# A change to a kernel

A Trainium2 kernel in Tile. Each change is traced through the code before it is run; then its result is given, and at the end why.

## The inputs

The reference program's inputs, by name, type and shape:

~~~text
x: float32 [2, 128, 64, 64]
L0_conv_embed_w: float32 [128, 128]
L0_conv_embed_b: float32 [128]
L0_conv_outc_w: float32 [128, 128]
L0_conv_outc_b: float32 [128]
L0_conv_ln_g: float32 [2, 128]
L0_conv_ln_b: float32 [2, 128]
L0_conv_in_w: float32 [2, 512, 128]
L0_conv_conv_w: float32 [2, 256, 1, 4]
L0_conv_conv_b: float32 [2, 256]
L0_conv_xproj_w: float32 [2, 40, 256]
L0_conv_dtproj_w: float32 [2, 256, 8]
L0_conv_dtproj_b: float32 [2, 256]
L0_conv_A_log: float32 [2, 256, 16]
L0_conv_ssm_D: float32 [2, 256]
L0_conv_mout_w: float32 [2, 128, 256]
L0_conv_ffn_w1: float32 [2, 512, 128]
L0_conv_ffn_b1: float32 [2, 512]
L0_conv_ffn_w2: float32 [2, 128, 512]
L0_conv_ffn_b2: float32 [2, 128]
L1_conv_Wq: float32 [128, 128, 3, 3]
L1_conv_bq: float32 [128]
L1_conv_Wk: float32 [128, 128, 3, 3]
L1_conv_bk: float32 [128]
L1_conv_Wv: float32 [128, 128, 3, 3]
L1_conv_bv: float32 [128]
L1_conv_Wo: float32 [128, 128, 1, 1]
L1_conv_bo: float32 [128]
L2_conv_wq: float32 [128, 128]
L2_conv_bq: float32 [128]
L2_conv_wk: float32 [128, 128]
L2_conv_bk: float32 [128]
L2_conv_wv: float32 [128, 128]
L2_conv_bv: float32 [128]
L2_conv_gamma: float32 [1]
L3_conv_conv_w: float32 [4, 128, 128, 3, 3]
L3_conv_conv_b: float32 [4, 128]
L3_conv_attn_in_w: float32 [384, 128]
L3_conv_attn_in_b: float32 [384]
L3_conv_attn_out_w: float32 [128, 128]
L3_conv_attn_out_b: float32 [128]
L3_conv_ln_g: float32 [128]
L3_conv_ln_b: float32 [128]
L3_conv_fus_w: float32 [128, 512]
L3_conv_fus_b: float32 [128]
~~~

## The kernel

This version passes the check below. Parts that the changes do not touch are left out, as marked.

~~~python
from contextlib import ExitStack
import concourse.bass as bass
from concourse import mybir
from concourse._compat import with_exitstack
F32 = mybir.dt.float32
AF = mybir.ActivationFunctionType
ALU = mybir.AluOpType
AX = mybir.AxisListType
PSUM = bass.MemoryType.PSUM
ACT = mybir.EngineType.Activation
B, C, H, W = 2, 128, 64, 64
N = H * W
P = 128
CH = 512
NCH = N // CH
RPC = CH // W
NL = 2
DS = 16
DI = 2 * C
NJ = DI // P
R = (C + 15) // 16
NX = R + 2 * DS
KC = 4
NH = 8
HD = C // NH
SCALES = (1, 2, 4, 8)
NS = len(SCALES)
LN_EPS = 1e-5
EXP_LN_SET = "natural_log_exp_and_others"
K_ID, K_CM, K_HS, K_VS, K_ONE = 0, 128, 256, 512, 528
NK = 656
_VEC = [("embed_b", 1), ("outc_b", 1)]
# ... lines 33 to 41 left out
VEC, NV = {}, 0
# ... lines 43 to 46 left out
NWL = 1872
WL_Z, WL_XP, WL_MO, WL_W1, WL_W2 = (i - DI for i in (WL_IN + DI, WL_XP, WL_MO, WL_W1, WL_W2))
WS_O, WS_Q, WS_K, WS_V, WS_IN, WS_OUT, WS_FUS = 0, 128, 256, 384, 512, 896, 1024
NWA = WS_IN
WS_IN, WS_OUT, WS_FUS = (i - NWA for i in (WS_IN, WS_OUT, WS_FUS))
NWS = 1536
@with_exitstack
def tile_conv_seq(ctx: ExitStack, tc, x, consts, vecs, wemb, wlay, wconv, wdt, wqkv, wsmall, wms, out):
    nc = tc.nc
    kp = ctx.enter_context(tc.tile_pool(name="const", bufs=1))
    kc = kp.tile([P, NK], F32, name="kc")
    vec = kp.tile([P, NV], F32, name="vec")
    xt = kp.tile([P, B, H + 2, W + 2], F32, name="xt")
    nc.sync.dma_start(kc, consts)
    nc.sync.dma_start(vec, vecs)
    def xv(b, c):
        return xt[:, b, 1 + c * RPC : 1 + (c + 1) * RPC, 1 : W + 1]
    def rows(ap):
        return ap.rearrange("p (h w) -> p h w", w=W)
    for b in range(B):
        nc.gpsimd.memset(xt[:, b, 0, :], 0.0)
        nc.gpsimd.memset(xt[:, b, H + 1, :], 0.0)
        nc.gpsimd.memset(xt[:, b, 1 : H + 1, 0:1], 0.0)
        nc.gpsimd.memset(xt[:, b, 1 : H + 1, W + 1 : W + 2], 0.0)
    def load_x(b, c):
        nc.sync.dma_start(xv(b, c), x[b, :, c * RPC : (c + 1) * RPC, :])
    ud = ctx.enter_context(tc.tile_pool(name="ufold", bufs=1, space=bass.MemoryType.DRAM))
    ufold = [ud.tile([P, 18, C], F32, name=f"ufold{k}") for k in range(3)]
    dkept = [ud.tile([P, 6, 18 * 16], F32, name=f"dkept{k}") for k in range(4)]
# ... lines 76 to 78 left out
    def v1(name, i=0):
        return vec[:, VEC[name] + i : VEC[name] + i + 1]
    def pick(row, k, m=P):
        return ident[:k, row : row + 1].to_broadcast([k, m])
    layers, scans = ctx.enter_context(ExitStack()), ctx.enter_context(ExitStack())
    with tc.manual_schedule(), ExitStack() as s:
        wp = layers.enter_context(tc.tile_pool(name="l0w", bufs=1))
        spl = layers.enter_context(tc.tile_pool(name="l0t", bufs=1))
        mm = layers.enter_context(tc.tile_pool(name="l0mm", bufs=2, space=PSUM))
        yp = layers.enter_context(tc.tile_pool(name="l0y", bufs=1, space=PSUM))
        sp = scans.enter_context(tc.tile_pool(name="l0s", bufs=1, side="right"))
        bc = scans.enter_context(tc.tile_pool(name="l0bc", bufs=1, space=PSUM, side="right"))
        dap = scans.enter_context(tc.tile_pool(name="l0da", bufs=4, space=PSUM, side="right"))
        dp = s.enter_context(tc.tile_pool(name="l0d", bufs=2, space=bass.MemoryType.DRAM))
        we = wp.tile([P, 2, C], F32, name="we")
        nc.sync.dma_start(we, wemb)
        sel = wp.tile([P, 32], F32, name="sel")
        nc.vector.tensor_reduce(sel, ident.rearrange("p (q m) -> p m q", q=4), AX.X, ALU.add)
        fsel = wp.tile([P, 4, 4, 32], F32, name="fsel")
        for g in range(4):
            nc.vector.tensor_copy(fsel[:, g], ident[:, 32 * g : 32 * g + 32].unsqueeze(1).to_broadcast([P, 4, 32]))
        def four(g):
            return fsel[:, g].rearrange("p q d -> p (q d)")
# ... lines 102 to 104 left out
        def load_layer(l):
            cw = sp.tile([P, KC + 1, DI], F32, name="cw", tag="h", bufs=5)
            nc.sync.dma_start(cw[:, KC, :], wlay[l][:, :DI])
            nc.sync.dma_start(cw[:, :KC, :].rearrange("p k d -> p (k d)"), wconv[l : l + 1, :].to_broadcast([P, KC * DI]))
            cws.append(cw)
            w = wp.tile([P, NWL - DI], F32, name=f"wl{l}")
            nc.sync.dma_start(w, wlay[l][:, DI:])
            d = wp.tile([R, DI], F32, name=f"wd{l}")
            nc.sync.dma_start(d, wdt[l])
            wl.append(w), wd.append(d)
        def prepare(l):
            an = wp.tile([P, NJ * DS], F32, name=f"an{l}")
            nc.scalar.activation(an, vec[:, VEC[f"A_log{l}"] : VEC[f"A_log{l}"] + NJ * DS], AF.Exp)
            nc.vector.tensor_scalar(an, an, -1.0, None, ALU.mult)
            a = wp.tile([P, NJ, 4, 4], F32, name=f"am{l}")
            for g in range(4):
                pa = mm.tile([P, NJ, DS], F32, name="pa", tag="mm")
# ... lines 122 to 125 left out
            u, cw = wp.tile([P, KC, DI], F32, name=f"wu{l}"), cws[l]
# ... lines 127 to 130 left out
        def load_rest():
            for which in range(3):
                raw = sp.tile([P, 3, 3, C], F32, name="raw", tag="h", bufs=5)
                nc.sync.dma_start(raw.rearrange("p y x c -> p (y x) c"), wqkv[:, which])
                raws.append(raw)
            for c in range(NCH):
                load_x(1, c)
# ... lines 138 to 143 left out
        def fold(which):
            g = [raws[which][:, :, k, :] for k in range(3)]
            lo, hi = (sp.tile([P, 3, 3, C], F32, name=n, tag="h", bufs=5) for n in ("ulo", "uhi"))
# ... lines 147 to 160 left out
        NI, NST, NSL = len(items), 8, 32
        st = [{} for _ in items]
        carries = {}
        prev_xn = [None]
        def has(i):
            return 0 <= i < NI
        def vl(name, i, k=0):
            return v1(f"{name}{items[i][1]}", k)
        def tv(i):
            b, _, c = items[i]
            return xv(b, c)
        def mmt(name, p=P):
            return mm.tile([p, CH], F32, name=name, tag="mm")
        def embed(i):
            if items[i][1] == 0:
                st[i]["pe"] = mmt("pe")
                nc.tensor.matmul(st[i]["pe"], lhsT=we[:, 0, :], rhs=tv(i), start=True, stop=True)
        def embed_out(i):
            if items[i][1] == 0:
                nc.scalar.activation(tv(i), rows(st[i].pop("pe")), AF.Identity, bias=v1("embed_b"))
        def ln_centre(w, k, i):
            pc = w["pc", k] = mmt("pc")
            nc.tensor.matmul(pc, lhsT=cm, rhs=tv(i), start=True, stop=True)
        def ln_square(w, k, i):
            if "sq" not in w:
                w["sq"] = spl.tile([P, 2, CH], F32, name="sq", tag="sq")
                w["cen"] = spl.tile([P, 2, CH], F32, name="cen", tag="cen")
            pc = w.pop(("pc", k))
            nc.scalar.activation(w["sq"][:, k, :], pc, AF.Square)
            nc.scalar.copy(w["cen"][:, k, :], pc)
        def ln_var(w, n):
            var = w["var"] = mmt("var", 2)
            for k in range(n):
                at = K_VS + 8 - k
                nc.tensor.matmul(var[:n], lhsT=kc[:, at : at + n], rhs=w["sq"][:, k, :], start=(k == 0), stop=(k == n - 1))
        def ln_eps(w, n):
            w["ve"] = spl.tile([2, CH], F32, name="ve", tag="ve")
            nc.scalar.activation(w["ve"][:n], w.pop("var")[:n], AF.Identity, bias=eps[:n])
        def ln_rs(w, n):
            w["rs"] = spl.tile([2, CH], F32, name="rs", tag="rs")
            nc.scalar.activation(w["rs"][:n], w["ve"][:n], AF.Ln)
            nc.scalar.activation(w["rs"][:n], w["rs"][:n], AF.Exp, scale=-0.5)
            w["nt"] = spl.tile([2, CH], F32, name="nt", tag="nt")
            nc.scalar.activation(w["nt"][:n], w["rs"][:n], AF.Square)
        def ln_newton(w, n):
            nt = w["nt"][:n]
            nc.gpsimd.tensor_tensor(nt, nt, w["ve"][:n], ALU.mult)
            nc.scalar.activation(nt, nt, AF.Identity, bias=c15[:n], scale=-0.5)
        def ln_step(w, n):
            rs = w["rs"][:n]
            nc.gpsimd.tensor_tensor(rs, rs, w["nt"][:n], ALU.mult)
        def ln_spread(w, k, n):
            w["pr", k] = mmt("pr")
            nc.tensor.matmul(w["pr", k], lhsT=pick(k, n), rhs=w["rs"][:n], start=True, stop=True)
        def ln_scale(w, k, i):
            cen = w["cen"][:, k, :]
            nc.vector.scalar_tensor_tensor(cen, cen, vl("ln_g", i), w.pop(("pr", k)), ALU.mult, ALU.mult)
        def ln_shift(w, k, i, second):
            if second:
                dst = st[i]["x2"] = spl.tile([P, CH], F32, name="x2", tag="x2")
            else:
                xn = st[i]["xn"] = sp.tile([P, KC - 1 + CH], F32, name="xn", tag="xn", bufs=2)
                if items[i][2] == 0:
                    nc.gpsimd.memset(xn[:, : KC - 1], 0.0)
                else:
                    nc.gpsimd.tensor_copy(xn[:, : KC - 1], prev_xn[0][:, CH : CH + KC - 1])
                prev_xn[0] = xn
                dst = xn[:, KC - 1 :]
            nc.scalar.activation(dst, w["cen"][:, k, :], AF.Identity, bias=vl("ln_b", i))
        def pu_taps(i, j, ks):
            w = st[i]
            if ks[0] == 0:
                if j == 0:
                    w["u"] = sp.tile([P, NJ, CH], F32, name="u", tag="u", bufs=3)
                w["pu"] = mmt("pu")
            for k in ks:
                nc.tensor.matmul(
                    w["pu"], lhsT=wu[items[i][1]][:, k, j * P : (j + 1) * P], rhs=w["xn"][:, k : k + CH],
                    start=(k == 0), stop=(k == KC - 1),
                )
        def pu_out(i, j):
            nc.scalar.activation(st[i]["u"][:, j, :], st[i].pop("pu"), AF.Identity, bias=vl("conv_b", i, j))
        def pz_mm(i, j):
            if j == 0:
                st[i]["z"] = spl.tile([P, NJ, CH], F32, name="z", tag="z", bufs=2)
            at = WL_Z + j * P
            st[i]["pz"] = mmt("pz")
            nc.tensor.matmul(st[i]["pz"], lhsT=wl[items[i][1]][:, at : at + P], rhs=st[i]["xn"][:, KC - 1 :], start=True, stop=True)
        def pz_out(i, j):
            nc.scalar.copy(st[i]["z"][:, j, :], st[i].pop("pz"))
        def silu(i, n):
            for o in [st[k][key] for k, key in ((n, "u"), (i, "z")) if has(k)]:
                nc.scalar.activation(o, o, AF.Silu)
            nc.scalar.preload_act_table_set(EXP_LN_SET)
        def xproj(i):
            w = st[i]
            pd = w["pd"] = mmt("pd", NX)
            for j in range(NJ):
                at = WL_XP + j * NX
                nc.tensor.matmul(pd, lhsT=wl[items[i][1]][:, at : at + NX], rhs=w["u"][:, j, :], start=(j == 0), stop=(j == NJ - 1))
        def xproj_out(i):
            st[i]["dbl"] = sp.tile([NX, CH], F32, name="dbl", tag="dbl")
            nc.scalar.copy(st[i]["dbl"], st[i].pop("pd"))
        def spread_bc(i, k):
            if k == 0:
                st[i]["dr"] = dp.tile([2 * DS, CH], F32, name="dr", tag="dr")
                nc.sync.dma_start(st[i]["dr"], st[i]["dbl"][R:])
            dr = st[i]["dr"]
            o = st[i]["bc", k] = sp.tile([P, 4, CH], F32, name=("bb", "cb")[k], tag=("bb", "cb")[k], bufs=2)
            for q in range(4):
                src = dr[k * DS + 4 * q : k * DS + 4 * q + 4, :].rearrange("(o m) f -> o (m f)", o=1)
                nc.sync.dma_start(o[32 * q : 32 * q + 32].rearrange("p m f -> p (m f)"), src.to_broadcast([32, 4 * CH]))
        def dtproj(i, j):
            st[i]["pt", j] = mmt("pt")
            nc.tensor.matmul(st[i]["pt", j], lhsT=wd[items[i][1]][:, j * P : (j + 1) * P], rhs=st[i]["dbl"][:R], start=True, stop=True)
        def soft_plus(i):
            w = st[i]
            w["dt"] = sp.tile([P, NJ, CH], F32, name="dt", tag="dt", bufs=2)
            for j in range(NJ):
                nc.scalar.activation(w["dt"][:, j, :], w.pop(("pt", j)), AF.Softplus, bias=vl("dt_b", i, j))
            nc.scalar.preload_act_table_set(EXP_LN_SET)
        def dt_end(i):
            w = st[i]
            w["dtu"] = sp.tile([P, NJ, CH], F32, name="dtu", tag="dtu", bufs=2)
            nc.gpsimd.tensor_tensor(w["dtu"], w["dt"], w["u"], ALU.mult)
        def spread_dt(g):
            i, s_ = divmod(g, NST)
            o = st[i]["dtb", s_] = sp.tile([P, CH], F32, name="dtb", tag="dtb", bufs=4)
            k = 32 * (s_ % 4)
            for q in range(4):
                nc.sync.dma_start(o[32 * q : 32 * q + 32, :], st[i]["dt"][k : k + 32, s_ // 4, :])
        def spread_dtu(g):
            i, s_ = divmod(g, NST)
            pdu = st[i]["pdu", s_] = bc.tile([P, CH], F32, name="pdu", tag="bc")
            nc.tensor.matmul(pdu, lhsT=four(s_ % 4), rhs=st[i]["dtu"][:, s_ // 4, :], start=True, stop=True)
        def times_b(g):
            i, s_ = divmod(g, NST)
            h = st[i]["h", s_] = sp.tile([P, 4, CH], F32, name="h", tag="h", bufs=5)
            pdu = st[i].pop(("pdu", s_))
            nc.vector.tensor_tensor(h, st[i]["bc", 0], pdu.unsqueeze(1).to_broadcast([P, 4, CH]), ALU.mult)
        def decay(t):
            g, m = divmod(t, 4)
            i, s_ = divmod(g, NST)
            j, gg = divmod(s_, 4)
            da = st[i]["da", s_, m] = dap.tile([P, CH], F32, name="da", tag="da")
            nc.scalar.activation(da, st[i]["dtb", s_], AF.Exp, scale=am[items[i][1]][:, j, gg, m : m + 1])
        def scan(t):
# ... lines 308 to 311 left out
            if (b, l) not in carries:
                carries[b, l] = sp.tile([P, NJ, 4, 4], F32, name="carry", tag="carry", bufs=2)
                nc.gpsimd.memset(carries[b, l], 0.0)
            h, da = st[i]["h", s_], st[i].pop(("da", s_, m))
            nc.vector.tensor_tensor_scan(h[:, m, :], da, h[:, m, :], carries[b, l][:, j, gg, m : m + 1], ALU.mult, ALU.add)
            if m == 3:
                nc.gpsimd.tensor_copy(carries[b, l][:, j, gg, :].unsqueeze(2), h[:, :, CH - 1 : CH])
                nc.gpsimd.tensor_tensor(h, h, st[i]["bc", 1], ALU.mult)
        def y_pair(g):
            i, s_ = divmod(g, NST)
            j, gg = divmod(s_, 4)
            if gg == 0:
                st[i]["py", j] = yp.tile([P, CH], F32, name="py", tag="y")
# ... lines 325 to 332 left out
        def y_out(i, j):
            u = st[i]["u"][:, j, :]
            nc.vector.scalar_tensor_tensor(u, u, vl("ssm_D", i, j), st[i].pop(("py", j)), ALU.mult, ALU.add)
        def gate(i):
            nc.gpsimd.tensor_tensor(st[i]["z"], st[i]["z"], st[i]["u"], ALU.mult)
        def mix_out(i):
            po = st[i]["po"] = mmt("po")
            for j in range(NJ):
                at = WL_MO + j * P
                nc.tensor.matmul(po, lhsT=wl[items[i][1]][:, at : at + P], rhs=st[i]["z"][:, j, :], start=(j == 0), stop=False)
            nc.tensor.matmul(po, lhsT=ident, rhs=tv(i), start=False, stop=True)
        def mix_add(i):
            nc.scalar.copy(tv(i), rows(st[i].pop("po")))
        def ffn_up(i, f):
            w = st[i]
            if f == 0:
                if i == NI - 1:
                    w["hid"] = spa.tile([P, 4, CH], F32, name="hid", tag="sc", bufs=3)
                else:
                    w["hid"] = sp.tile([P, 4, CH], F32, name="hid", tag="h", bufs=5)
            ph = mmt("ph")
            at = WL_W1 + f * P
            nc.tensor.matmul(ph, lhsT=wl[items[i][1]][:, at : at + P], rhs=w["x2"], start=True, stop=True)
            nc.scalar.activation(w["hid"][:, f, :], ph, AF.Identity, bias=vl("ffn_b1", i, f))
        def gelu(i):
            nc.scalar.activation(st[i]["hid"], st[i]["hid"], AF.Gelu)
            nc.scalar.preload_act_table_set(EXP_LN_SET)
        def ffn_down(i, fs):
            if fs[0] == 0:
                st[i]["pf"] = mmt("pf")
            for f in fs:
                at = WL_W2 + f * P
                nc.tensor.matmul(st[i]["pf"], lhsT=wl[items[i][1]][:, at : at + P], rhs=st[i]["hid"][:, f, :], start=(f == 0), stop=False)
            if fs[-1] == 3:
                nc.tensor.matmul(st[i]["pf"], lhsT=ident, rhs=tv(i), start=False, stop=True)
        def ffn_add(i):
            b, l, c = items[i]
            if l == NL - 1:
                xr = st[i]["xr"] = spl.tile([P, CH], F32, name="xr", tag="xr")
                nc.sync.dma_start(xr, x[b, :, c * RPC : (c + 1) * RPC, :].rearrange("c h w -> c (h w)"))
            nc.scalar.activation(tv(i), rows(st[i].pop("pf")), AF.Identity, bias=vl("ffn_b2", i))
        def out_mm(i):
            if items[i][1] == NL - 1:
                st[i]["po"] = mmt("po2")
                nc.tensor.matmul(st[i]["po"], lhsT=we[:, 1, :], rhs=tv(i), start=True, stop=False)
                nc.tensor.matmul(st[i]["po"], lhsT=ident, rhs=st[i].pop("xr"), start=False, stop=True)
        def out_add(i):
            if items[i][1] == NL - 1:
                nc.scalar.activation(tv(i), rows(st[i].pop("po")), AF.Identity, bias=v1("outc_b"))
            st[i].clear()
        def background(i):
            todo = [[] for _ in range(NSL)]
            def at(t, f, *a):
                todo[t].append((f, a))
# ... lines 387 to 391 left out
            if has(p):
                at(7, y_out, p, 1), at(7, gate, p)
                at(9, mix_out, p), at(11, mix_add, p)
            if has(n):
                at(0, pu_taps, n, 0, (0, 1)), at(1, pu_taps, n, 0, (2, 3)), at(2, pu_out, n, 0)
# ... lines 397 to 426 left out
        eps = wp.tile([P, 1], F32, name="eps")
        nc.gpsimd.memset(eps, LN_EPS)
        c15 = wp.tile([P, 1], F32, name="c15")
        nc.gpsimd.memset(c15, 1.5)
        NG, NT = NI * NST, NI * NSL
        def slot(i, todo, t_):
# ... lines 433 to 446 left out
            for f, a in todo[t_]:
                f(*a)
        for i in range(-2, NI):
            todo = background(i)
            for t_ in range(NSL):
                slot(i, todo, t_)
        todo = background(NI)
        for t_ in range(8):
            slot(NI, todo, t_)
        scans.close()
        wbig = ctx.enter_context(tc.tile_pool(name="wbig", bufs=1, side="right", reuse_waits="tile"))
        wa = wbig.tile([P, NWA], F32, name="wa")
        uw = wbig.tile([P, NS, 9, C], F32, name="uw", tag="wbig")
        nc.sync.dma_start(wa, wsmall[:, :NWA])
        QG = 256
        NB, NTH = P // 32, N // P // 2
        NU = 8 * N // QG
        LAG = 14
        spa = s.enter_context(tc.tile_pool(name="ata", bufs=1, reuse_waits="tile", side="right"))
        pss = s.enter_context(tc.tile_pool(name="atps", bufs=2, reuse_waits="tile", space=PSUM, side="right"))
        psq = s.enter_context(tc.tile_pool(name="atpq", bufs=1, reuse_waits="tile", space=PSUM, side="right"))
        runs = [(l, b) for l in range(2) for b in range(B)]
        sta = {}
        def put(dst, src, bias):
            nc.scalar.activation(dst, src, AF.Identity, bias=bias)
        def bias(r, which):
            return v1("b" + "qkv"[which] + "12"[runs[r][0]])
        where = {}
        def load(which, half):
            slot = sta["ring"] = (sta.get("ring", -1) + 1) % 3
            where[which, half] = slot
            nc.sync.dma_start(uw[:, slot], ufold[which][:, 9 * half : 9 * half + 9, :])
        dlo = uw[:, 3].rearrange("p a c -> p (a c)").rearrange("p (s y j) -> p s y j", s=4, j=16)
        def inputs(r, cc):
            dhi = sta["dhi"] = spa.tile([P, 2, 18, 16], F32, name="dhi", tag="d")
            d = [dlo[:, k] for k in range(4)] + [dhi[:, k] for k in range(2)]
            b = runs[r][1]
            def x1(k):
                return xt[:, b, 16 * cc : 16 * cc + 18, k : k + W - 3 : 4]
# ... lines 486 to 500 left out
        def keep(cc):
            nc.sync.dma_start(dkept[cc][:, :4, :], dlo.rearrange("p s y j -> p s (y j)"))
            nc.sync.dma_start(dkept[cc][:, 4:, :], sta["dhi"].rearrange("p s y j -> p s (y j)"))
        def fetch(cc):
            dhi = sta["dhi"] = spa.tile([P, 2, 18, 16], F32, name="dhi", tag="d")
            for k, d in enumerate((dlo[:, :2], dlo[:, 2:], dhi)):
                nc.sync.dma_start(d.rearrange("p s y j -> p s (y j)"), dkept[cc][:, 2 * k : 2 * k + 2, :])
        def products_by(which, w=None):
            pa = pss.tile([P, 4, QG], F32, name="pa", tag="s")
            pb = psq.tile([P, 2, QG], F32, name="pb", tag="q")
            for slot, dst in enumerate((pa[:, 2, :], pa[:, 0, :], pa[:, 3, :], pa[:, 1, :], pb[:, 0, :], pb[:, 1, :])):
                d = dlo[:, slot] if slot < 4 else sta["dhi"][:, slot - 4]
                for y in range(3):
                    rhs = d[:, y : y + 16, :].rearrange("p h j -> p (h j)")
                    lhsT = uw[:, where[which, slot // 3], 3 * (slot % 3) + y, :] if w is None else w[:, 3 * slot + y, :]
                    nc.tensor.matmul(dst, lhsT=lhsT, rhs=rhs, start=(y == 0), stop=(y == 2))
                yield
            return pa, pb
        def products(which):
            by = products_by(which)
            while True:
                try:
                    next(by)
                except StopIteration as end:
                    return end.value
        def outputs(pa, pb, dst, bias):
            tt, stt = nc.vector.tensor_tensor, nc.vector.scalar_tensor_tensor
            df = spa.tile([P, 2, QG], F32, name="df", tag="df")
# ... lines 529 to 539 left out
        def dense(r, which, at, n, ps):
            w = WS_Q + which * C
            rhs = xt[:, runs[r][1], 1 + at // W : 1 + (at + n) // W, 1 : W + 1]
            nc.tensor.matmul(ps, lhsT=wa[:, w : w + C], rhs=rhs, start=True, stop=True)
        NCC = N // (4 * QG)
        def chunks(r, which, to):
            for cc in range(NCC):
                dst = to(cc)
                if runs[r][0]:
                    pp = pss.tile([P, 2, CH], F32, name="pp", tag="s")
                    for i in range(2):
                        dense(r, which, (2 * cc + i) * CH, CH, pp[:, i, :])
                    put(dst.rearrange("p (a f) -> p a f", a=2), pp, bias(r, which))
                else:
                    pp = products(which)
                    if cc + 1 < NCC:
                        fetch(cc + 1)
                    outputs(*pp, [dst[:, i * QG : (i + 1) * QG] for i in range(4)], bias(r, which))
        def keys(r):
            k = sta["k"] = spa.tile([P, N], F32, name="k", tag="k")
            chunks(r, 1, lambda cc: k[:, cc * 4 * QG : (cc + 1) * 4 * QG])
        vs = {}
        def turned(cc):
            for i in range(2):
                pt = psa.tile([P, 4, P], F32, name="pvt", tag="acc")
                for a in range(4):
                    at = (4 * i + a) * P
                    nc.tensor.transpose(pt[:, a, :], vs[cc][:, at : at + P], ident)
                at = (2 * cc + i) * 4
                nc.scalar.copy(sta["vt"][:, at : at + 4, :], pt)
        def values(r):
            sta["vt"] = spa.tile([P, N // P, C], F32, name="vt", tag="vt")
            def to(cc):
                if cc > 1:
                    turned(cc - 2)
                vs[cc] = spa.tile([P, 4 * QG], F32, name="vs", tag="tr", bufs=2)
                return vs[cc]
            chunks(r, 2, to)
            turned(NCC - 2)
            turned(NCC - 1)
        def queries(r, cc):
            for i in range(4):
                sta["q", r, 4 * cc + i] = spa.tile([P, QG], F32, name="q", tag="q", bufs=5)
            outputs(*products(0), [sta["q", r, 4 * cc + i] for i in range(4)], bias(r, 0))
        def query(r, grp):
            ps = psq.tile([P, QG], F32, name="pqq", tag="q")
            dense(r, 0, grp * QG, QG, ps)
            q = sta["q", r, grp] = spa.tile([P, QG], F32, name="q", tag="q", bufs=5)
            put(q, ps, bias(r, 0))
        def score(r, u):
            grp, w = divmod(u, 8)
            it, c2 = divmod(w, 4)
            if c2 == 0:
                sta["mx"] = spa.tile([P, NCH // 2], F32, name="mx", tag="mx", bufs=2)
            if c2 % 2 == 0:
                sta["sc", r, u // 4, c2 // 2] = spa.tile([P, N // 2], F32, name="sc", tag="sc", bufs=3)
            pq = pss.tile([P, 2, CH], F32, name="pq", tag="s")
# ... lines 597 to 604 left out
        def exponentials(r, blk):
            scale = 1.0 if runs[r][0] else float(C) ** -0.5
            nm = spa.tile([P, 1], F32, name="nm", tag="nm", bufs=2)
            nc.vector.tensor_reduce(nm, sta["mx"], AX.X, ALU.max)
            nc.vector.tensor_scalar(nm, nm, -scale, None, ALU.mult)
            sm = sta["sm", r, blk] = spa.tile([P, 2], F32, name="sm", tag="sm", bufs=2)
            for hh in range(2):
                sc = sta["sc", r, blk, hh]
                nc.scalar.activation(sc, sc, AF.Exp, bias=nm, scale=scale, accum_out=sm[:, hh : hh + 1])
        def turn(r, blk, hh):
            grp, it = divmod(blk, 2)
            if hh == 0:
                if it == 0:
                    sta["rec", r, grp] = sp.tile([P, 2], F32, name="rec", tag="rec", bufs=2)
                rec = sta["rec", r, grp][:, it : it + 1]
                nc.vector.tensor_reduce(rec, sta.pop(("sm", r, blk)), AX.X, ALU.add)
                nc.vector.reciprocal(rec, rec)
            if it == 0:
                sta["pt", r, grp, hh] = sp.tile([P, QG // 32, NTH, 32], F32, name="pt", tag="pt", bufs=4)
            pt = sta["pt", r, grp, hh]
            tr = spa.tile([P, NB, NTH, 32], F32, name="tr", tag="tr", bufs=2)
            nc.vector.transpose(tr, sta.pop(("sc", r, blk, hh)).rearrange("p (t r f) -> p r t f", r=NB, f=32))
            for t in range(NB):
                for ib in range(NB):
# ... lines 629 to 631 left out
                    if t == 0:
                        nc.gpsimd.tensor_copy(dst, src)
                    elif t == 1:
                        nc.scalar.dma_start(dst, src)
                    else:
                        nc.sync.dma_start(dst, src)
        def product(r, u):
            grp, w = divmod(u, 8)
            if w == 0:
                sta["po", r, grp] = psa.tile([P, QG], F32, name="po", tag="acc")
            for jt in range(4 * w, 4 * w + 4):
                rhs = sta["pt", r, grp, jt // NTH][:, :, jt % NTH, :]
                nc.tensor.matmul(sta["po", r, grp], lhsT=sta["vt"][:, jt, :], rhs=rhs, start=(jt == 0), stop=(jt == N // P - 1))
        def diagonals(r, grp):
            for it in range(2):
                dg = sta["dg", it] = sp.tile([P, P], F32, name="dg", tag="dg", bufs=2)
                nc.vector.tensor_scalar(dg, ident, sta["rec", r, grp][:, it : it + 1], None, ALU.mult)
        def spread(r, grp):
            pr = psm.tile([P, QG], F32, name="pr", tag="m")
            for it in range(2):
                nc.tensor.matmul(pr[:, it * P : (it + 1) * P], lhsT=ones, rhs=sta["dg", it], start=True, stop=True)
            rb = sta["rb", r, grp] = sp.tile([P, QG], F32, name="rb", tag="rb", bufs=2)
            nc.scalar.copy(rb, pr)
        def xg(r, grp):
            l, b = runs[r]
            if l:
                k = QG // W
                return xt[:, b, 1 + grp * k : 1 + (grp + 1) * k, 1 : W + 1]
            cc, i = divmod(grp, 4)
            return xt[:, b, 1 + 16 * cc : 17 + 16 * cc, 1 + i : W + 1 : 4]
        def divide(r, grp):
            on = sta["on", r, grp] = sp.tile([P, QG], F32, name="on", tag="on")
            nc.vector.tensor_tensor(on, sta.pop(("po", r, grp)), sta.pop(("rb", r, grp)), ALU.mult)
            if runs[r][0]:
                nc.vector.scalar_tensor_tensor(xg(r, grp), rows(on), v1("gamma"), xg(r, grp), ALU.mult, ALU.add)
        def finish_mm(r, grp):
            if not runs[r][0]:
                sta["p2", r, grp] = psm.tile([P, QG], F32, name="p2", tag="m")
                nc.tensor.matmul(sta["p2", r, grp], lhsT=wa[:, WS_O : WS_O + C], rhs=sta["on", r, grp], start=True, stop=True)
        def finish(r, grp):
            if not runs[r][0]:
                nc.vector.scalar_tensor_tensor(xg(r, grp), sta.pop(("p2", r, grp)).rearrange("p (h w) -> p h w", w=16), v1("bo1"), xg(r, grp), ALU.add, ALU.add)
        def in_turn(f, u0):
            r, u = divmod(now - u0, NU)
            if 0 <= r < len(runs):
                f(r, u)
        NALL = len(runs) * NU
        LO, HI = 0, 1
        once = ExitStack()
        uv = once.enter_context(tc.tile_pool(name="ato", bufs=1, reuse_waits="tile", side="right")).tile([P, 18, C], F32, name="uv")
        def beginning():
# ... lines 683 to 688 left out
            for i in range(4):
                sta["q", 0, i] = spa.tile([P, QG], F32, name="q", tag="q", bufs=5)
# ... lines 691 to 693 left out
            k = sta["k"] = spa.tile([P, N], F32, name="k", tag="k")
            sta["vt"] = spa.tile([P, N // P, C], F32, name="vt", tag="vt")
            for cc in range(NCC):
# ... lines 697 to 699 left out
                if cc % 2 == 0:
                    both = spa.tile([P, 2, 4 * QG], F32, name="vs", tag="tr", bufs=2)
                vs[cc] = both[:, cc % 2, :]
                pp = yield from products_by(2, uv)
                ahead = inputs(0, cc + 1) if cc + 1 < NCC else []
                for f in ahead[:8]:
                    f()
# ... lines 707 to 711 left out
        for k in range(8, 2 * NSL):
            if k == NSL:
                todo = background(NI + 1)
            for _ in range(int(beside[k - 8]) if k - 8 < len(beside) else 0):
                next(steps, None)
            slot(NI + k // NSL, todo, k % NSL)
        for _ in steps:
            pass
        once.close()
        layers.close()
        sp = s.enter_context(tc.tile_pool(name="ats", bufs=1, reuse_waits="tile"))
        psa = s.enter_context(tc.tile_pool(name="atpa", bufs=2, reuse_waits="tile", space=PSUM))
        psm = s.enter_context(tc.tile_pool(name="atpm", bufs=1, reuse_waits="tile", space=PSUM))
        for now in range(NALL + LAG + 10):
            r, u = divmod(now, NU)
            w = now % 8
            if now < NALL:
                if u == 0:
                    if r == 2:
                        wm = wbig.tile([P, NS, 9, C], F32, name="wm", tag="wbig")
# ... lines 732 to 793 left out
    with ExitStack() as s, tc.manual_schedule():
        sp = s.enter_context(tc.tile_pool(name="mss", bufs=1, reuse_waits="tile"))
        mm = s.enter_context(tc.tile_pool(name="msmm", bufs=3, reuse_waits="tile", space=PSUM))
        pac = s.enter_context(tc.tile_pool(name="mspa", bufs=1, reuse_waits="tile", space=PSUM))
        pwp = s.enter_context(tc.tile_pool(name="mspw", bufs=1, reuse_waits="tile", space=PSUM))
        ws = sp.tile([P, NWS - NWA], F32, name="ws")
        nc.sync.dma_start(ws, wsmall[:, NWA:])
        spread = sp.tile([P, NS, P], F32, name="spread")
        spr = sp.tile([P, NS, NH], F32, name="spr")
        nc.vector.tensor_reduce(spr, ident.rearrange("p (s h t) -> p t h s", s=NS, h=NH), AX.X, ALU.add)
        for ti in range(NS):
            src = spr[:, ti, :].unsqueeze(2).to_broadcast([P, NH, HD])
            nc.vector.tensor_copy(spread[:, ti, :].rearrange("p (h d) -> p h d", h=NH), src)
        mean = sp.tile([P, 32], F32, name="mean")
        nc.vector.tensor_scalar(mean, ones[:, :32], 1.0 / P, None, ALU.mult)
        wout = ws[:, WS_OUT : WS_OUT + C]
        wt = sp.tile([P, C], F32, name="wt")
        wc = sp.tile([P, C], F32, name="wc")
        pt = mm.tile([P, CH], F32, name="pwt", tag="mm")
        nc.tensor.transpose(pt[:, :C], wout, ident)
        nc.scalar.copy(wt, pt[:, :C])
        pt = mm.tile([P, CH], F32, name="pwc", tag="mm")
        nc.tensor.matmul(pt[:, :C], lhsT=wt, rhs=cm, start=True, stop=True)
        nc.scalar.copy(wc, pt[:, :C])
        bcen = sp.tile([P, 1], F32, name="bcen")
        pt = mm.tile([P, CH], F32, name="pbc", tag="mm")
        nc.tensor.matmul(pt[:, :1], lhsT=cm, rhs=v1("attn_out_b"), start=True, stop=True)
        nc.scalar.copy(bcen, pt[:, :1])
        wfus = sp.tile([P, NS, C], F32, name="wfus")
        wf = ws[:, WS_FUS : WS_FUS + NS * C].rearrange("p (s c) -> p s c", s=NS)
        nc.vector.tensor_scalar(wfus, wf, v1("ln_g3"), None, ALU.mult)
        bfus = sp.tile([P, 1], F32, name="bfus")
        pt = mm.tile([P, CH], F32, name="pbf", tag="mm")
        for si in range(NS):
            nc.tensor.matmul(pt[:, :1], lhsT=wf[:, si, :], rhs=v1("ln_b3"), start=(si == 0), stop=(si == NS - 1))
        nc.vector.tensor_tensor(bfus, pt[:, :1], v1("fus_b"), ALU.add)
        eps = sp.tile([P, 1], F32, name="eps")
        nc.gpsimd.memset(eps, LN_EPS)
        c15 = sp.tile([P, 1], F32, name="c15")
        nc.gpsimd.memset(c15, 1.5)
        b4 = sp.tile([P, 1], F32, name="b4")
        nc.vector.tensor_scalar(b4, v1("conv_b3", 1), 0.25, None, ALU.mult)
        wgt = {}
        for si in (2, 3):
            wgt[si] = sp.tile([P, SCALES[si]], F32, name=f"wgt{si}")
            for k in range(SCALES[si]):
                w = (k + 0.5) / SCALES[si] - 0.5
                nc.gpsimd.memset(wgt[si][:, k : k + 1], w if w > 0 else w + 1.0)
        items = [(b, c) for b in range(B) for c in range(NCH)]
        NI = len(items)
        st = [{} for _ in items]
        low = {}
        coarse = {}
        def has(i):
            return 0 <= i < NI
        def mmt(name):
            return mm.tile([P, CH], F32, name=name, tag="mm")
        def means(b):
            prev, off = xt[:, b], 1
            for si in range(1, NS):
                sc_ = SCALES[si]
                hh = H // sc_
                t1 = sp.tile([P, 2 * hh, hh], F32, name=f"t1_{si}", tag="prod", bufs=6)
                sm = sp.tile([P, hh, hh], F32, name=f"sm_{si}", tag=f"fl{si}")
                e = off + 2 * hh
                nc.vector.tensor_tensor(t1, prev[:, off:e, off:e:2], prev[:, off:e, off + 1 : e : 2], ALU.add)
                nc.vector.tensor_tensor(sm, t1[:, 0 : 2 * hh : 2, :], t1[:, 1 : 2 * hh : 2, :], ALU.add)
                xs = coarse["xs", si] = sp.tile([P, hh + 2, hh + 2], F32, name=f"xs_{si}", tag=f"xs{si}")
                nc.gpsimd.memset(xs, 0.0)
                nc.scalar.activation(xs[:, 1 : hh + 1, 1 : hh + 1], sm, AF.Copy, scale=1.0 / (sc_ * sc_))
                prev, off = sm, 0
        def coarse_conv(si, r0):
            hh = H // SCALES[si]
            if r0 == 0:
                coarse["fl", si] = sp.tile([P, hh, hh], F32, name=f"fl_{si}", tag=f"fl{si}")
            rn = min(hh, CH // hh)
            pcv = mmt("pcs")[:, : rn * hh]
            xs = coarse["xs", si]
            for tap in range(9):
                dy, dx = divmod(tap, 3)
                nc.tensor.matmul(
                    pcv, lhsT=wm[:, si, tap, :], rhs=xs[:, r0 + dy : r0 + dy + rn, dx : dx + hh], start=(tap == 0), stop=(tap == 8)
                )
            dst = coarse["fl", si][:, r0 : r0 + rn, :]
            src = pcv.rearrange("p (h w) -> p h w", w=hh)
            if si == 1:
                nc.scalar.activation(dst, src, AF.Identity, bias=b4, scale=0.25)
            else:
                nc.scalar.activation(dst, src, AF.Identity, bias=v1("conv_b3", si))
        def columns(si):
# ... lines 884 to 886 left out
            df = sp.tile([P, hh, hh - 1], F32, name=f"df_{si}", tag="prod", bufs=6)
            nc.vector.tensor_tensor(df, fl[:, :, 1:], fl[:, :, : hh - 1], ALU.subtract)
            lo = sp.tile([P, hh + 2, W], F32, name=f"lo_{si}", tag=f"lo{si}")
# ... lines 890 to 900 left out
            if si > 1:
                di = sp.tile([P, hh + 1, W], F32, name=f"di_{si}", tag=f"di{si}")
                nc.vector.tensor_tensor(di, lo[:, 1:, :], lo[:, : hh + 1, :], ALU.subtract)
            low[si] = lo, di
        def conv(i, taps):
            b, c = items[i]
            if not taps:
                return
            if taps[0] == 0:
                st[i]["pf"] = mmt("pf")
            for tap in taps:
                dy, dx = divmod(tap, 3)
                rhs = xt[:, b, c * RPC + dy : (c + 1) * RPC + dy, dx : dx + W]
                nc.tensor.matmul(st[i]["pf"], lhsT=wm[:, 0, tap, :], rhs=rhs, start=(tap == 0), stop=(tap == 8))
        def conv_out(i):
            nc.scalar.activation(st[i]["f"][:, 0, :], st[i].pop("pf"), AF.Identity, bias=v1("conv_b3", 0))
        def features(i):
            b, c = items[i]
            f = st[i]["f"] = sp.tile([P, NS, CH], F32, name="f", tag="f", bufs=3)
            fv, (lo, _) = rows(f[:, 1, :]), low[1]
            for k in range(2):
                far = 4 * c + 2 * k
                nc.gpsimd.tensor_scalar(fv[:, k::2, :], lo[:, 4 * c + 1 : 4 * c + 5, :], 3.0, None, ALU.mult)
                nc.gpsimd.tensor_tensor(fv[:, k::2, :], fv[:, k::2, :], lo[:, far : far + 4, :], ALU.add)
            for si in (2, 3):
                n, h = RPC // SCALES[si], SCALES[si] // 2
                shape = [P, n, h, W]
                fv, (lo, di) = f[:, si, :].rearrange("p (n k w) -> p n k w", n=n, w=W), low[si]
                for k in range(2):
                    half, r = fv[:, :, k * h : (k + 1) * h, :], n * c + k
                    w = wgt[si][:, k * h : (k + 1) * h].unsqueeze(1).unsqueeze(3).to_broadcast(shape)
                    nc.gpsimd.tensor_tensor(half, di[:, r : r + n, :].unsqueeze(2).to_broadcast(shape), w, ALU.mult)
                    nc.gpsimd.tensor_tensor(half, half, lo[:, r : r + n, :].unsqueeze(2).to_broadcast(shape), ALU.add)
        def project(i, m, si):
            pq = mmt("pqkv")
            at = WS_IN + m * C
            nc.tensor.matmul(pq, lhsT=ws[:, at : at + C], rhs=st[i]["f"][:, si, :], start=True, stop=True)
# ... lines 938 to 941 left out
            if m == 2:
                v = st[i]["v", si] = sp.tile([P, CH], F32, name="v", tag="v", bufs=5)
                nc.scalar.activation(v, pq, AF.Identity, bias=v1("attn_in_b", m))
                return
            if si == 0:
                st[i][name] = sp.tile([P, NS, CH], F32, name=name, tag=name)
            nc.scalar.activation(st[i][name][:, si, :], pq, AF.Identity, bias=v1("attn_in_b", m))
        def product(i, ti):
            pr = st[i]["prod", ti] = sp.tile([P, NS, CH], F32, name="prod", tag="prod", bufs=6)
            k = st[i].pop(("k", ti)).unsqueeze(1).to_broadcast([P, NS, CH])
            nc.vector.scalar_tensor_tensor(pr, k, v1("attn_in_b", 1), st[i]["q"], ALU.add, ALU.mult)
        def scores(i, ti):
            if ti == 0:
                st[i]["psc"] = pac.tile([P, CH], F32, name="psc", tag="acc")
            pr, at = st[i].pop(("prod", ti)), K_HS + P - ti
            for si in range(NS):
                nc.tensor.matmul(
                    st[i]["psc"][32 * si : 32 * si + 32, :], lhsT=kc[:, at : at + 32], rhs=pr[:, si, :],
                    start=(ti == 0), stop=(ti == NS - 1), tile_position=(0, 32 * si),
                )
        G4 = CH // NS
        def soft_max(i):
            tt = st[i]["tt"] = sp.tile([P, CH], F32, name="tt", tag="tt")
            nc.vector.transpose(tt, st[i].pop("psc"))
            tv = tt.rearrange("p (g t) -> p g t", t=NS)
            mx = sp.tile([P, G4], F32, name="mx4", tag="sm4")
            nc.vector.tensor_reduce(mx, tv, AX.X, ALU.max)
            nc.vector.tensor_tensor(tv, tv, mx.unsqueeze(2).to_broadcast([P, G4, NS]), ALU.subtract)
        def soft_exp(i):
            tt = st[i]["tt"]
            nc.scalar.activation(tt, tt, AF.Exp, scale=float(HD) ** -0.5)
        def soft_sum(i):
            tt = st[i].pop("tt")
            tv = tt.rearrange("p (g t) -> p g t", t=NS)
            sm = sp.tile([P, G4], F32, name="sm4", tag="sm4")
            nc.vector.tensor_reduce(sm, tv, AX.X, ALU.add)
            nc.vector.reciprocal(sm, sm)
            nc.vector.tensor_tensor(tv, tv, sm.unsqueeze(2).to_broadcast([P, G4, NS]), ALU.mult)
            st[i]["at"] = sp.tile([P, CH], F32, name="at", tag="at")
            nc.vector.transpose(st[i]["at"], tt)
        def weights(i, ti):
            pw = st[i]["pw"] = pwp.tile([P, NS, CH], F32, name="pw", tag="pw")
            for si in range(NS):
                r = slice(32 * si, 32 * si + 32)
                nc.tensor.matmul(
                    pw[:, si, :], lhsT=spread[r, ti, :], rhs=st[i]["at"][r, :], start=True, stop=True, tile_position=(32 * si, 0)
                )
        def weighted(i, ti):
            o = st[i]["ov", ti] = sp.tile([P, NS, CH], F32, name="ov", tag="prod", bufs=6)
            v = st[i].pop(("v", ti)).unsqueeze(1).to_broadcast([P, NS, CH])
            nc.vector.tensor_tensor(o, v, st[i].pop("pw"), ALU.mult)
        def add_ov(eng, i, a, b):
            o = st[i]["ov", a]
            eng.tensor_tensor(o, o, st[i].pop(("ov", b)), ALU.add)
        def mix_out(i, si):
            w = st[i]
            if si == 0:
                w["cen"] = sp.tile([P, NS, CH], F32, name="cen", tag="cen")
                w["sq"] = sp.tile([P, NS, CH], F32, name="sq", tag="prod", bufs=6)
            po = mmt("po")
            nc.tensor.matmul(po, lhsT=cm, rhs=w["f"][:, si, :], start=True, stop=False)
            nc.tensor.matmul(po, lhsT=wc, rhs=w["ov", 0][:, si, :], start=False, stop=True)
            nc.scalar.activation(w["sq"][:, si, :], po, AF.Square, bias=bcen)
            nc.scalar.activation(w["cen"][:, si, :], po, AF.Identity, bias=bcen)
        def variance(i):
            w = st[i]
            pva = w["pva"] = pac.tile([P, CH], F32, name="pva", tag="acc")
            for si in range(NS):
                nc.tensor.matmul(
                    pva[32 * si : 32 * si + 32, :], lhsT=mean, rhs=w["sq"][:, si, :], start=True, stop=True,
                    tile_position=(0, 32 * si),
                )
            rs = w["rs"] = sp.tile([P, CH], F32, name="rs", tag="rs")
            nc.scalar.activation(rs, pva, AF.Ln, bias=eps)
            nc.scalar.activation(rs, rs, AF.Exp, scale=-0.5)
            w["nt"] = sp.tile([P, CH], F32, name="nt", tag="tt")
            nc.scalar.activation(w["nt"], rs, AF.Square)
        def newton(i):
            w = st[i]
            nc.vector.scalar_tensor_tensor(w["nt"], w.pop("pva"), LN_EPS, w["nt"], ALU.add, ALU.mult)
            nc.scalar.activation(w["nt"], w["nt"], AF.Identity, bias=c15, scale=-0.5)
            nc.vector.tensor_tensor(w["rs"], w["rs"], w["nt"], ALU.mult)
        def factors(i):
            w = st[i]
            prs = w["prs"] = pwp.tile([P, NS, CH], F32, name="prs", tag="pw")
            for si in range(NS):
                r = slice(32 * si, 32 * si + 32)
                nc.tensor.matmul(
                    prs[:, si, :], lhsT=ident[r, 32 * si : 32 * si + 1].to_broadcast([32, P]), rhs=w["rs"][r, :],
                    start=True, stop=True, tile_position=(32 * si, 0),
                )
        def normalise(i):
            w = st[i]
            nc.vector.tensor_tensor(w["cen"], w["cen"], w.pop("prs"), ALU.mult)
        def fuse(i, sis):
            w = st[i]
            if sis[0] == 0:
                w["pfus"] = pac.tile([P, CH], F32, name="pfus", tag="acc")
            for si in sis:
                nc.tensor.matmul(w["pfus"], lhsT=wfus[:, si, :], rhs=w["cen"][:, si, :], start=(si == 0), stop=(si == NS - 1))
            if sis[-1] < NS - 1:
                return
            b, c = items[i]
            ot = sp.tile([P, CH], F32, name="ot", tag="ot")
            nc.scalar.activation(ot, w["pfus"], AF.Identity, bias=bfus)
            nc.sync.dma_start(out[b, :, c * RPC : (c + 1) * RPC, :].rearrange("c h w -> c (h w)"), ot)
            w.clear()
        def period(n, extra):
            o, p, m, r = n - 1, n, n + 1, n + 2
            def do(i, f, *a):
                if has(i):
                    f(i, *a)
            def more(k):
                for f, a in extra.get((n, k), ()):
                    f(*a)
            do(r, features)
            do(r, conv, (0, 1))
            for ti in range(NS):
                do(m, product, ti)
                if ti == 0:
                    do(o, normalise)
                do(p, weights, ti)
                if ti + 2 < NS:
                    do(m, project, 1, ti + 2)
                if ti > 0:
                    do(m, scores, ti - 1)
                do(p, weighted, ti)
                if ti == 1 and has(p):
                    add_ov(nc.gpsimd, p, 0, 1)
                if ti == 0:
                    do(o, fuse, range(NS))
                do(r, conv, ((), (2, 3), (4, 5), (6, 7))[ti])
                more(ti)
            do(m, scores, NS - 1)
            if has(p):
                add_ov(nc.vector, p, 2, 3)
                add_ov(nc.vector, p, 0, 2)
            do(m, soft_max)
            do(r, conv, (8,))
            do(r, conv_out)
            for si in range(NS):
                do(m, project, 2, si)
            do(m, soft_exp)
            do(m, soft_sum)
            more(4)
            for si in range(NS):
                do(p, mix_out, si)
            more(5)
            do(p, variance)
            for si in range(NS):
                if si == 2:
                    do(p, newton)
                do(r, project, 0, si)
            do(r, project, 1, 0)
            do(p, factors)
            do(r, project, 1, 1)
            more(6)
        means(0)
        for r0 in (0, 16):
            coarse_conv(1, r0)
        coarse_conv(2, 0), coarse_conv(3, 0)
        for si in range(1, NS):
            columns(si)
        last = NCH - 3
        extra = {
            (last - 3, 4): [(means, (1,))],
            (last - 2, 1): [(coarse_conv, (1, 0))], (last - 2, 3): [(coarse_conv, (1, 16))],
            (last - 1, 1): [(coarse_conv, (2, 0))], (last - 1, 3): [(coarse_conv, (3, 0))],
            (last, 4): [(columns, (si,)) for si in range(1, NS)],
        }
        for n in range(-2, NI + 1):
            period(n, extra)
def _layout(i):
    import numpy as np
    def cols(a):
        a = a.reshape(-1, P, *a.shape[1:])
        return np.moveaxis(a, 1, 0).reshape(P, -1)
    f = {k[8:] if k.startswith("L0_conv_") else k: np.asarray(v) for k, v in i.items()}
    v = {"embed_b": f["embed_b"], "outc_b": f["outc_b"]}
    for l in range(NL):
        for name, key in (
            ("ln_g", "ln_g"), ("ln_b", "ln_b"), ("conv_b", "conv_b"), ("dt_b", "dtproj_b"), ("ssm_D", "ssm_D"),
            ("ffn_b1", "ffn_b1"), ("ffn_b2", "ffn_b2"), ("A_log", "A_log"),
        ):
            v[f"{name}{l}"] = f[key][l]
    for n in "qkvo":
        v[f"b{n}1"] = f[f"L1_conv_b{n}"]
    for n in "qkv":
        v[f"b{n}2"] = f[f"L2_conv_b{n}"]
    v["gamma"] = np.broadcast_to(f["L2_conv_gamma"], (P,))
    v["conv_b3"] = f["L3_conv_conv_b"].reshape(-1)
    for n in ("attn_in_b", "attn_out_b", "fus_b"):
        v[n] = f["L3_conv_" + n]
    v["ln_g3"], v["ln_b3"] = f["L3_conv_ln_g"], f["L3_conv_ln_b"]
    wlay = np.stack([
        np.concatenate([
            f["in_w"][l].T, cols(f["xproj_w"][l].T), cols(f["mout_w"][l].T), f["ffn_w1"][l].T, cols(f["ffn_w2"][l].T),
        ], axis=1)
        for l in range(NL)
    ])
    wsmall = [f["L1_conv_Wo"][:, :, 0, 0].T] + [f[f"L2_conv_w{n}"].T for n in "qkv"]
    wsmall += [f["L3_conv_attn_in_w"].T, f["L3_conv_attn_out_w"].T, cols(f["L3_conv_fus_w"].T)]
    consts = np.zeros((P, NK), np.float32)
    ch = np.arange(P)
    consts[ch, K_ID + ch] = 1.0
    consts[:, K_CM : K_CM + P] = np.eye(P) - 1.0 / P
    consts[ch, K_HS + P + 4 * (ch // HD)] = 1.0
    consts[:, K_VS + 8] = 1.0 / P
    consts[:, K_ONE : K_ONE + P] = 1.0
    return {
        "x": f["x"],
        "consts": consts,
        "vecs": np.concatenate([cols(v[n]) for n, _ in _VEC], axis=1),
        "wemb": np.stack([f["embed_w"].T, f["outc_w"].T], axis=1),
        "wlay": wlay,
        "wconv": f["conv_w"][:, :, 0, :].transpose(0, 2, 1).reshape(NL, KC * DI),
        "wdt": f["dtproj_w"].transpose(0, 2, 1),
        "wqkv": np.stack([f[f"L1_conv_W{n}"].transpose(1, 2, 3, 0).reshape(C, 9, C) for n in "qkv"], axis=1),
        "wsmall": np.concatenate(wsmall, axis=1),
        "wms": f["L3_conv_conv_w"].transpose(2, 0, 3, 4, 1).reshape(C, NS, 9, C),
    }
_ORDER = ["x", "consts", "vecs", "wemb", "wlay", "wconv", "wdt", "wqkv", "wsmall", "wms"]
def kernel(**inputs):
    import numpy as np
    import concourse.bacc as bacc
    import concourse.tile as tile
    from concourse.bass_utils import run_bass_kernel_spmd as run
    nc = bacc.Bacc("TRN2", target_bir_lowering=False, num_devices=1)
    laid = _layout(inputs)
    arrays, args = {}, []
    for name in _ORDER:
        a = np.ascontiguousarray(laid[name])
        arrays[f"in_{name}"] = a
        args.append(nc.dram_tensor(f"in_{name}", a.shape, mybir.dt.from_np(a.dtype), kind="ExternalInput").ap())
    args.append(nc.dram_tensor("out_0", (B, C, H, W), F32, kind="ExternalOutput").ap())
    with tile.TileContext(nc) as tc:
        tile_conv_seq(tc, *args)
    r = run(nc, [arrays], core_ids=[0])
    return r.results[0]["out_0"]
~~~

## The check

Each version is built for the chip and then run in the instruction-level simulator with its race detector on. The run must end, and the outputs must be finite and agree with the reference within bounds. A version can fail by a data race, a semaphore race, a deadlock, NaN or inf, wrong values, a read of memory that it has not written, or a refusal by the build. The simulator fills memory that was never written with NaN and refuses most reads of bytes that still belong to an earlier tile. Tile gives a tile its slot at its first write; tiles of one tag take their slots in the order in which the code first writes them, while other ready work may be reordered; a deadlock over slots is found when the kernel is built. The race detector takes semaphore waits and drains, with what follows from them, as order. Queue order serves between TensorE's matmuls and transposes, except in the row-tile case below; on another engine it does not order a compute instruction's write after an earlier compute instruction's read, whatever the distance. It also counts as data races, when nothing orders them, two engines on one PSUM bank and 32-partition quadrant, reads included; two matmuls from different row tiles of one tiling mode into one bank and quadrant; and two Pool instructions in which different Q7 cores both read or both write the same 16 partitions, the cores being counted from each operand's start partition. A wait on an engine's compute instruction covers its earlier compute instructions. Most reads of SBUF or PSUM bytes last written under another tensor's name are refused, padding included.

## Change 1, to the kernel above

~~~diff
--- before.py
+++ after.py
@@ -1093,9 +1093,33 @@
                     do(p, newton)
                 do(r, project, 0, si)
             do(r, project, 1, 0)
-            do(p, factors)
+            if p != NI - 2:
+                do(p, factors)
             do(r, project, 1, 1)
             more(6)
+        def ending():
+            o, p = NI - 2, NI - 1
+            for ti in range(NS):
+                weights(p, ti)
+                weighted(p, ti)
+                if ti == 1:
+                    add_ov(nc.gpsimd, p, 0, 1)
+            factors(o)
+            normalise(o)
+            fuse(o, range(NS))
+            add_ov(nc.vector, p, 2, 3)
+            a, b = st[p]["ov", 0], st[p].pop(("ov", 2))
+            for si in range(NS):
+                nc.vector.tensor_tensor(a[:, si, :], a[:, si, :], b[:, si, :], ALU.add)
+            for si in range(NS):
+                mix_out(p, si)
+            variance(p)
+            newton(p)
+            factors(p)
+            w = st[p]
+            for si in range(NS):
+                nc.vector.tensor_tensor(w["cen"][:, si, :], w["cen"][:, si, :], w["prs"][:, si, :], ALU.mult)
+                fuse(p, (si,))
         means(0)
         for r0 in (0, 16):
             coarse_conv(1, r0)
@@ -1109,8 +1133,9 @@
             (last - 1, 1): [(coarse_conv, (2, 0))], (last - 1, 3): [(coarse_conv, (3, 0))],
             (last, 4): [(columns, (si,)) for si in range(1, NS)],
         }
-        for n in range(-2, NI + 1):
+        for n in range(-2, NI - 1):
             period(n, extra)
+        ending()
 def _layout(i):
     import numpy as np
     def cols(a):
~~~

### Trace

1. Hunks in diff order.
 - `period`: `factors(p)` is skipped when p = NI - 2. This touches PSUM tag "pw" and reads `rs`.
 - `ending()` is new. It covers items 14 and 15, with tags "pw", "prod", "cen", "rs", "tt", "acc", "mm" and "ot". It adds per-`si` DVE adds and multiplies on [P, CH] slices and calls `fuse(p, (si,))`.
 - The driver loop stops at n = NI - 2, then calls `ending()`.

2. Range of items. B = 2 and NCH = 8, so NI = 16. The old loop ran n = -2..16; the new one runs n = -2..14. At n = 14, o = 13, p = 14, m = 15 and r = 16. `has(16)` is false, so no feature, conv or projection work exists for r. At n = 14 item 15 still gets `product`, `scores`, `soft_max`, `project(.., 2, si)`, `soft_exp` and `soft_sum`. Item 14 gets `weights` through `newton`, without `factors`. For item 15 the old n = 15 did weights, weighted, adds, mix, variance, newton and factors, and the old n = 16 did normalise and fuse. All of these appear in `ending`. For item 14, `factors`, `normalise` and `fuse` appear too. None is done twice.

3. Are any `extra` keys lost? `last` = 13, so the keys run over n = 10..13, all below 15. The `means(1)` and `columns` calls still run.

4. First, middle and guard trips. At n = -2, p = -2 and `do` rejects it. At n = 5, p = 5 is not 14, so `factors(5)` runs as before. Only p = 14 defers it. The guard changes nothing else.

5. Does deferring `factors(14)` let its `rs` be overwritten? Tag "rs" has one slot. `rs`(14) is written in `variance(14)` and `newton(14)`. The next tile of that tag comes from `variance(p)` for 15, which the code writes after `factors(o)`. The reader precedes the next owner, so the bytes are right and no slot cycle forms. Tag "tt": nt(14) is last read in `newton(14)`, before nt(15).

6. Tag "pw", one slot of four banks. First-write order: pw(14,3), pw(15,0), pw(15,1), pw(15,2), pw(15,3), prs(14), prs(15). Each pw(15,ti) is consumed by `weighted(p, ti)` before the next is written. prs(14) follows `weighted(15,3)` and is consumed by `normalise(o)`, before prs(15). Is there a wait cycle? For the slot, each PE write waits on a DVE read whose inputs come from earlier PE matmuls. That closes forward.

7. Row tiles. The Trainium skill's PSUM page warns that two TensorE writes from different row tiles into one bank and quadrant collide. `weights` and `factors` both write bank `si` from `tile_position=(32 * si, 0)`. Bank 2, for example, always gets row tile 64. The new sequence keeps bank and row tile paired, including pw(15,3) to prs(14), where the DVE read also lies between.

8. Tag "cen", one slot. cen(14) is written in `mix_out(14, ..)` in period 14, after `fuse(13)`. In `ending` its multiply and its four fuse matmuls come before `mix_out(p, 0)` creates cen(15). If this order were reversed the slot would deadlock; `fuse(o, range(NS))` stands above `mix_out(p, si)`, so it is not.

9. Tag "prod", six slots. After period 14, sq(14) and ov(14,0) are the last holders, and their readers `variance(14)` and `mix_out(14, si)` are already in the program. `ending` writes ov(15,0) and ov(15,1), folds 1 into 0, then writes ov(15,2) and ov(15,3). Even counting names still held in `st[14]`, which now clears only in `fuse(o, ..)`, the peak is sq(14), ov(14,0) and three ov(15) tiles: five. At sq(15), ov(15,0) and ov(15,2) are held through `a, b`, which makes three in all. Six slots suffice.

10. Tag "acc", one bank. Order: pva(14), pfus(14), pva(15), pfus(15). pva(14) is read by ACT `Ln` and by DVE in `newton(14)`, before pfus(14). pfus(14) is read by ACT into `ot` before pva(15). pva(15) is read in `variance(p)` and `newton(p)` before `fuse(p, (0,))`. Each reader stands before the next owner.

11. Split fuse. `sis` = (0,): `sis[0] == 0` creates `pfus`, start is True and stop False, and 0 < 3 returns. (1,) and (2,) add with start False. (3,) sets stop, then evacuates and clears. Does anything clear the has_written bits between them? Only DVE multiplies lie between the four matmuls, and the PSUM page says VectorE writes neither set nor clear the bits. The group accumulates four terms as before. `range(NS)[-1]` = 3 also works for item 14.

12. The split normalise. The DVE reads `w["prs"][:, si, :]`, one bank, and `cen` slice `si`, both [P, 512]. One input is in PSUM and one in SBUF, with an SBUF output, which VectorE may do. Could DVE read bank 0 while `factors(p)` writes bank 1? Those are separate banks, and each read depends on its own bank's matmul. PE reads cen slice 0 while DVE writes slice 1: disjoint bytes. The fuse matmul for slice `si` depends on the multiply printed above it. `prs` is not popped, but no later "pw" tile waits for it, and `w.clear()` follows.

13. The split add. `add_ov(nc.gpsimd, p, 0, 1)` updates ov0 on Pool, using SBUF only. `add_ov(nc.vector, p, 2, 3)` updates ov2. Then `a[:, si, :] += b[:, si, :]` runs over four slices, giving ov0+ov1+ov2+ov3 as before. The Vector page says the DRAIN does not make a same-engine read-after-write safe; these are ordinary tile accesses outside any critical section, so the dependency from the ov2 write to the slice reads receives its semaphore. `mix_out(p, si)` reads only slice `si` of ov0. All inputs start at partition 0, so no mixed-quadrant hang arises.

14. Names and remaining reads. `at`(15) and `v`(15,0..3) are written in period 14 under those names, and no later `soft_sum` or `project` replaces them. `f`(15) stays, as no `features` call follows. `bcen`, `mean`, `wfus` and `ident` are unchanged. The left-out lines of `project` are the same for item 15. Tag "ot": ot(14) is stored by DMA before ot(15) is written, through the slot's release. No new tile shape or tag is added.

15. Weighing. The change moves `factors(14)` past the weights of item 15 and cuts three whole-tile operations into slices, with the same arithmetic. The riskiest new access is `factors(o)` reading rs(14) and taking the "pw" slot after pw(15,3). It is closed by `factors(o)` standing after `weighted(p, ti)` and before `variance(p)`. No fault was found, so the forecast is that the version passes.

Verdict before the run: it passes the check (chance of passing: 93 in 100).

### Result

The version passed the check.

## Why change 1 passed

A near version deadlocked:

~~~text
DeadlockException: Deadlock detected!
Tile cen_26809 (needed by I-26815, InstActivation from kernel.py::1005) is waiting for a slot of tag 'cen' (without tag= or offset=, a tile's tag is its name) of pool 'mss' (bufs=1); all of that tag's slots are held by cen_26734.
Tile po_26826 (needed by I-26827, InstMatmult from kernel.py::1002) is waiting for a slot of tag 'mm' of pool 'msmm' (bufs=3); all of that tag's slots are held by po_26811, po_26816, po_26821.
If the tiles on a line above must be live at the same time, raise bufs= for their tag or give some of them another tag.
  line 1203, in kernel: with tile.TileContext(nc) as tc:
~~~

From that version to this one:

~~~diff
--- before.py
+++ after.py
@@ -1037,5 +1037,5 @@
             w = st[i]
             if sis[0] == 0:
-                w["pfus"] = mmt("pfus") if i == NI - 2 else pac.tile([P, CH], F32, name="pfus", tag="acc")
+                w["pfus"] = pac.tile([P, CH], F32, name="pfus", tag="acc")
             for si in sis:
                 nc.tensor.matmul(w["pfus"], lhsT=wfus[:, si, :], rhs=w["cen"][:, si, :], start=(si == 0), stop=(si == NS - 1))
@@ -1106,14 +1106,13 @@
                     add_ov(nc.gpsimd, p, 0, 1)
             factors(o)
+            normalise(o)
+            fuse(o, range(NS))
             add_ov(nc.vector, p, 2, 3)
             a, b = st[p]["ov", 0], st[p].pop(("ov", 2))
             for si in range(NS):
                 nc.vector.tensor_tensor(a[:, si, :], a[:, si, :], b[:, si, :], ALU.add)
-            normalise(o)
             for si in range(NS):
                 mix_out(p, si)
-            fuse(o, (0, 1))
             variance(p)
-            fuse(o, (2, 3))
             newton(p)
             factors(p)
~~~

Pool `mss` has `bufs=1`, and `cen` is allocated without `bufs=`, so items 14 and 15 share one slot. The easiest place to break is the first `cen` write of item 15, in `mix_out(p, 0)`. It can start only after the last reader of item 14's `cen`, the four matmuls of `fuse(o, range(NS))`. In this version `normalise(o)` and that fuse are written before the `mix_out(p, si)` loop, so the slot comes free from work ahead of it in the queue.

The near version had `normalise(o)` before the loop but `fuse(o, (0, 1))` after it and `fuse(o, (2, 3))` after `variance(p)`. The message names I-26815, an activation waiting for the `cen` slot held by cen_26734. That is likely the `Identity` write of `mix_out(p, 0)`, with cen_26734 being item 14's tile. The first `po` cannot be released before that activation reads it. The second and third fill tag `mm` (`bufs=3`), and the fourth, po_26826, waits at I-26827 on TensorE. The fuse matmuls that would release `cen` stand behind it on TensorE, under `manual_schedule`, so the wait closes on itself. The rule comes from the message and from the settled slot behaviour: a tile's slot is taken at its first write and, in a tag with `bufs=1`, must first have been released by its earlier owner, whose release depends on all its accessors.

On a chip. No chip run of this version is shown, and a pass in the simulator leaves that open.

The trace in hindsight. The forecast was right. Step 8 decided it: it found the single `cen` slot, said a reversed order "would deadlock", and named `fuse(o, range(NS))` above `mix_out(p, si)`. The near version's run confirms that.

Step 3 is false: "`last` = 13, so the keys run over n = 10..13". The code has `last = NCH - 3`, which is 5, so the keys run over n = 2..5. They still lie within -2..14, so no `extra` call is lost. Step 15 miscounts when it says the change cuts "three whole-tile operations into slices": only two were whole-tile, the add of ov(15,2) and the multiply by `prs`, since `fuse` already issued one matmul per `si` and only its call was split.

Step 14 relied on left-out lines of `project`. The pass settles, for the simulator, the doubts about the single-slot tags `pw` and `acc` and the split accumulation in `fuse`.

To carry over. When a pipeline's tail is reordered by hand under `manual_schedule`, check for each single-slot tag that every reader of the old tile, on its own engine's queue, stands before the instructions that can stall on the new tile's first write. Count the slots of the tag feeding that write too, since here three held `po` tiles carried the stall from the activation to TensorE.
